# A change to a kernel

A Trainium2 kernel in raw Bass. Each change is traced through the code before it is run; then its result is given, and at the end why.

## The inputs

From the reference program:

~~~python
kernel_name = 'mk_early_fusion_embed_d4_tok_img768_r4_b00562'
~~~

The reference program's inputs, by name, type and shape:

~~~text
x: float32 [16, 3, 84, 84]
x_txt: int32 [16, 77]
L0_tok_conv_w: float32 [192, 3, 16, 16]
L0_tok_conv_b: float32 [192]
L0_tok_pos_table: float32 [1024, 192]
L0_txt_token_embeddings: float32 [50257, 192]
L0_attn_position_embeds: float32 [511, 192]
L0_attn_Wq: float32 [4, 48, 192]
L0_attn_Wk: float32 [4, 48, 192]
L0_attn_bk: float32 [768]
L0_attn_Wv: float32 [4, 48, 48]
L0_attn_bv: float32 [192]
L0_attn_r_kernel: float32 [192, 12, 64]
L0_attn_r_w_bias: float32 [12, 64]
L0_attn_r_r_bias: float32 [12, 64]
L0_attn_Wo: float32 [192, 192]
L0_attn_bo: float32 [192]
L0_attn_gamma: float32 [192]
L0_attn_beta: float32 [192]
L0_ffn_slots: float32 [64, 192]
L0_ffn_scale: float32 [64]
L0_ffn_fc1_weight: float32 [64, 192, 768]
L0_ffn_fc1_bias: float32 [64, 768]
L0_ffn_fc2_weight: float32 [64, 768, 192]
L0_ffn_fc2_bias: float32 [64, 192]
L0_ffn_norm_weight: float32 [192]
L1_attn_ln1_g: float32 [192]
L1_attn_ln1_b: float32 [192]
L1_attn_in_proj_w: float32 [192, 768]
L1_attn_conv_w: float32 [384, 4]
L1_attn_conv_b: float32 [384]
L1_attn_out_proj_w: float32 [384, 192]
L1_attn_ln2_g: float32 [192]
L1_attn_ln2_b: float32 [192]
L1_attn_qkv_w: float32 [192, 576]
L1_attn_qkv_b: float32 [576]
L1_attn_attn_proj_w: float32 [192, 192]
L1_attn_attn_proj_b: float32 [192]
L1_attn_ln3_g: float32 [192]
L1_attn_ln3_b: float32 [192]
L1_attn_ffn1_w: float32 [192, 768]
L1_attn_ffn1_b: float32 [768]
L1_attn_ffn2_w: float32 [768, 192]
L1_attn_ffn2_b: float32 [192]
L1_ffn_router_w: float32 [8, 192]
L1_ffn_w1: float32 [8, 512, 192]
L1_ffn_w2: float32 [8, 192, 512]
L2_attn_w_q: float32 [192, 768]
L2_attn_w_k: float32 [192, 768]
L2_attn_w_v: float32 [192, 768]
L2_attn_w_o: float32 [768, 192]
L2_attn_b_o: float32 [192]
L2_ffn_in_weight: float32 [768, 192]
L2_ffn_in_bias: float32 [768]
L2_ffn_out_weight: float32 [768, 192]
L3_attn_W_qkv: float32 [192, 576]
L3_attn_b_qkv: float32 [576]
L3_ffn_router_w: float32 [8, 192]
L3_ffn_w1: float32 [8, 192, 768]
L3_ffn_b1: float32 [8, 768]
L3_ffn_w2: float32 [8, 768, 192]
L3_ffn_b2: float32 [8, 192]
~~~

## The kernel

This version passes the check below. Parts that the changes do not touch are left out, as marked.

~~~python
from contextlib import ExitStack, contextmanager
import numpy as np
import concourse.bass as bass
from concourse import mybir
F32 = mybir.dt.float32
I32 = mybir.dt.int32
ACT = mybir.ActivationFunctionType
ALU = mybir.AluOpType
AX = mybir.AxisListType
NB = 16
T = 102
NPATCH = 25
D = 192
KD = 96
GB = 4
NG = NB // GB
TG = GB * T
HEADS = 12
HPU = 3
UPB = HEADS // HPU
TU = HPU * T
FF = 768
FT = FF // 128
NSLOT = 64
NE = 8
# ... lines 26 to 29 left out
RING = 4
QUADS = 16
# ... lines 32 to 35 left out
ROUND = 1.5 * 2.0 ** 23
YTC = 3 * NSLOT // 2 * NB + 2 * NB
QRING = 3
TILE = 128
PICKS = 2 * NB
TILES = (2 * NB * T + NE * (TILE - 1)) // TILE
XRING, WRING, YRING, HRING = 7, 5, 4, 2
# ... lines 43 to 48 stand in the diff
W1_LOADS = 6 + 8 + 8
W2_LOADS = 8 + 6
ROW_PARTS = ((0, 96), (96, T))
STORED = NG * 2 * 2 * 16
SBANKS, TBANKS, OBANKS, XBANKS, FBANKS = (0, 1), (2, 3), (4, 5), (6, 7), (2, 3, 6, 7)
class Count:
    def __init__(self, who, notes):
        self.who, self.notes = who, notes
        self.total, self.turn, self.per = {}, {}, {}
# ... lines 58 to 60 left out
    def now(self, name):
        n = self.total.get(name, 0) + self.turn.get(name, 0)
        per = self.per.get(name, 0)
        return n + self.i * per if self.i is not None and per else n
    def one(self, name, by=1):
        self.turn[name] = self.turn.get(name, 0) + by
        return by
    def take(self, name, by=1):
        self.one(name, by)
        return self.now(name)
    def bank(self, banks):
        n = self.turns_of_banks.get(banks, 0)
        self.turns_of_banks[banks] = n + 1
        return banks[n % len(banks)]
    def first_banks(self):
        self.turns_of_banks = {}
# ... lines 77 to 79 left out
        self.turn, self.per, self.turns_of_banks = {}, {}, {}
        self.i = None
    @contextmanager
    def loop(self, engine, times):
        self._settle(1)
        key = (self.who, self.loops)
        self.loops += 1
        self.per = dict(self.notes.get(key, {}))
        with engine.Fori(0, times) as i:
            self.i = i
            yield i
            self.notes[key] = dict(self.turn)
        self._settle(times)
def build(nc, t, out, scratch, flat, notes):
# ... lines 94 to 96 left out
    with ctx:
        def sb(name, shape, dt=F32):
            return ctx.enter_context(nc.sbuf_tensor(name, shape, dt))
        sem = {}
# ... lines 101 to 103 left out
        KZ = sb("KZ", [128, 2, 6, TG])
        KT, HT = KZ[:, 0, :, :], KZ[:, 1, :, :]
        KALL = KZ[:].rearrange("p a k t -> p (a k) t")
# ... lines 107 to 111 left out
        XN = sb("XN", [T, GB, D])
        X1 = sb("X1", [T, GB, D])
        XT = sb("XT", [KD, 2, TG])
        QT = sb("QT", [128, 6, TG])
# ... lines 116 to 129 left out
        second = sb("DW1", [T, GB * NSLOT])
# ... lines 131 to 150 left out
        def load_first(engine, q):
            j, s = q % QRING, RING * q
            rows = t["fc1"][s:s + RING].rearrange("s p k f -> (p k) s f")
            engine.dma_start(FULL[j], rows[0:128]).then_inc(sem[f"fc1_loaded{j}"], 16)
# ... lines 155 to 174 left out
        HG = [flat_ht[:, j * FF:(j + 1) * FF] for j in range(HRING)]
        ONEHOT = flat_kt[0:T, 0:PICKS * TILE // 2].rearrange("p (j s) -> p j s", j=PICKS)
        NAMED = AREA[0:T, 0:PICKS * HALVES].rearrange("p (j n) -> p j n", j=PICKS)
        XS = [V[:].rearrange("p (b d) -> p b d", b=NB), SLOTS[0:T, 0:NB * D].rearrange("p (b d) -> p b d", b=NB)]
# ... lines 179 to 200 left out
        MXU, SMU, RCU = (sb(name, [T, 4, GB]) for name in ("MXU", "SMU", "RCU"))
# ... lines 202 to 264 left out
        g1 = a1(KD, 3, 2)
        b1 = a1(KD, 3, 2)
        wqkv1, wqk1 = a1(KD, 2, 3 * D), a1(KD, 2, 2 * 384)
        bqk1, bv1 = a1(128, 6), a1(T, D)
        wp1, bp1 = a1(128, 3, D), a1(T, D)
# ... lines 270 to 273 left out
        wq2, wk2, wv2 = a2(KD, 2, FF), a2(KD, 2, FF), a2(KD, 2, FF)
        wo2, bo2 = a2(128, 6, D), a2(T, D)
# ... lines 276 to 319 left out
        UNITS = GB * UPB
        STEPS = UNITS + 7
        PROJBANK = OBANKS[1]
        SCORES, VALUES = (SBANKS + XBANKS[:1], SBANKS), (OBANKS[:1] + XBANKS[1:], OBANKS[:1])
# ... lines 324 to 339 left out
        def _(sp):
            at = Count("sp", notes)
            def load(dst, src, name):
                sp.dma_start(dst, src).then_inc(sem[name], at.one(name, 16))
            sp.sem_inc(sem["pr_stored"], at.one("pr_stored", 64))
# ... lines 345 to 352 left out
            for g in range(4):
                rows = slice((g % 2) * 48, (g % 2) * 48 + 48)
# ... lines 355 to 366 left out
            with at.loop(sp, NG) as g:
                for bb in range(GB):
                    here = scratch[bass.ds(g * GB + bb, 1)].rearrange("o t n -> (o t) n")
                    sp.wait_ge(sem["pr_ready"], at.take("pr_ready"))
                    for r0, r1 in ROW_PARTS:
                        sp.dma_start(here[r0:r1], PR[bb % 2][r0:r1].rearrange("p h n -> p (h n)")
                                     ).then_inc(sem["pr_stored"], at.one("pr_stored", 16))
# ... lines 374 to 422 left out
            def load_experts(w1, n):
                sp.wait_ge(sem["experts_known"], at.take("experts_known"))
                for i in range(TILES):
# ... lines 426 to 429 left out
                    rows = w1[bass.ds(e, 1)].rearrange("o p k f -> (o p k) f")
                    all_rows, half_rows = first_weights(r, n)
                    sp.dma_start(all_rows, rows[0:128, 0:n]).then_inc(sem[f"expert_in{r}"], 16)
# ... lines 433 to 438 left out
            def load_outputs():
                for r in range(YRING):
                    sp.wait_ge(sem[f"scattered{r}"], at.take(f"scattered{r}", 16 * len(range(r, TILES, YRING))))
# ... lines 442 to 463 left out
            with at.loop(sp, NG) as g:
                sp.wait_ge(sem["out_ready"], at.take("out_ready"))
                for p0, p1 in ROW_PARTS:
                    sp.dma_start(out[p0:p1, bass.ds(g * GB, GB), :], H[p0:p1, bass.ds(g * GB, GB), :]
                                 ).then_inc(sem["out_stored"], at.one("out_stored", 16))
            sp.wait_ge(sem["out_stored"], 2 * 16 * NG)
        @block.gpsimd
        def _(pool):
            at = Count("pool", notes)
            def step(ins):
                ins.then_inc(sem["pool_step"], at.one("pool_step"))
# ... lines 475 to 495 left out
            def power(half, rows=T, width=GB):
                pool.wait_ge(sem["power_in"], at.take("power_in"))
                pool.tensor_tensor(RS[0:rows, 0:width], VE[0:rows, 0:width], expo[0:rows, half, 0:width],
                                   ALU.pow).then_inc(sem["power_out"], at.one("power_out"))
# ... lines 500 to 503 left out
            def probabilities(powers_behind=()):
                for n in range(UNITS):
# ... lines 506 to 509 left out
                    scale = RCU[:, n % 4, 0:HPU].unsqueeze(2).to_broadcast([T, HPU, T])
                    pool.tensor_tensor(p, p, scale, ALU.mult).then_inc(sem["probs_ready"], 1)
            def dispatch(g):
                for p, n, rows, name in ((CW[g % 2], g % 2, T, "combine_in"), (DP[g % 2], 2 + g % 2, NSLOT, "dispatch_in")):
                    pool.wait_ge(sem["sums_ready"], at.take("sums_ready"))
                    scale = RCU[0:rows, n, 0:GB].unsqueeze(2).to_broadcast([rows, GB, p.shape[2]])
                    pool.tensor_tensor(p, p, scale, ALU.mult).then_inc(sem[name], 1)
            powers(1)
            pool.wait_ge(sem["power_out"], at.now("power_out"))
            for half in range(2):
                pool.memset(KZ[64 - 64 * half:128 - 64 * half, half, :, :], 0.0
                            ).then_inc(sem["halves_cleared"], at.one("halves_cleared"))
# ... lines 522 to 559 left out
            pool.memset(bqk1, 0.0).then_inc(sem["area_cleared"], 1)
# ... lines 561 to 563 left out
            for k in range(2):
                for q in range(2):
                    dst = wqk1[:, k, q * 384:(q + 1) * 384].rearrange("p (j u d) -> p u j d", j=HPU, d=32)
# ... lines 567 to 569 left out
            def gate(place):
                for c in range(CT3):
                    pool.wait_ge(sem["gate_ready"], at.take("gate_ready"))
                    pool.tensor_tensor(QT[:, CT3 * place + c, :], HT[:, c, :], HT[:, 3 + c, :], ALU.mult
                                       ).then_inc(sem["gated"], at.one("gated"))
# ... lines 575 to 585 left out
            pool.memset(KZ[:], 0.0).then_inc(sem["halves_cleared"], at.one("halves_cleared"))
# ... lines 587 to 622 left out
            for r in range(YRING):
                pool.wait_ge(sem[f"scattered{r}"], 16 * len(range(r, TILES, YRING)))
            for half in range(2):
                pool.memset(KZ[64 - 64 * half:128 - 64 * half, half, :, :], 0.0
                            ).then_inc(sem["halves_cleared"], at.one("halves_cleared"))
# ... lines 628 to 634 left out
        def _(dve):
            at = Count("dve", notes)
            tt, ts, stt = dve.tensor_tensor, dve.tensor_scalar, dve.scalar_tensor_tensor
            def step(ins):
                ins.then_inc(sem["vector_step"], at.one("vector_step"))
                dve.wait_ge(sem["vector_step"], at.now("vector_step"))
            def give(ins, name):
                ins.then_inc(sem[name], at.one(name))
            def full(k):
                dve.wait_ge(sem[f"bank_full{k}"], at.take(f"bank_full{k}"))
                return psum[k]
# ... lines 646 to 648 left out
            def free(ins, k):
                ins.then_inc(sem[f"bank_free{k}"], at.one(f"bank_free{k}"))
                dve.wait_ge(sem[f"bank_free{k}"], at.now(f"bank_free{k}"))
# ... lines 652 to 654 left out
            def passed(banks, n=1):
                for _ in range(n):
                    k = at.bank(banks)
                    at.one(f"bank_full{k}")
                    at.one(f"bank_free{k}")
# ... lines 660 to 717 left out
            def inverse_sums(n):
                dve.wait_ge(sem["exp_ready"], at.take("exp_ready"))
                give(dve.reciprocal(RCU[:, n % 4, 0:HPU], SMU[:, n % 4, 0:HPU]), "sums_ready")
                dve.wait_ge(sem["sums_ready"], at.now("sums_ready"))
            def attention(dv, pos, finish, between=None):
                for s in range(STEPS + 1):
                    n = s - 6
                    if 0 <= n < UNITS and av_filled(dv, n % UPB):
                        tile, k = 3 * av_place(dv, HPU * (n % UPB))[3], VALUES[pos][fill_of(dv, n) % len(VALUES[pos])]
                        dve.wait_ge(sem["values_ready"], at.take("values_ready"))
                        src = psum[k][:, 0:3 * T].rearrange("p (k t) -> p k t", k=3)
                        give(dve.tensor_copy(OT[n // UPB % 2][:, tile:tile + 3, :], src), "values_taken")
                        dve.wait_ge(sem["values_taken"], at.now("values_taken"))
                    if s < UNITS:
                        minima(s, pos)
                    if 0 <= s - 1 < UNITS:
                        inverse_sums(s - 1)
                    for bb in range(GB):
                        if s - 1 == proj_step(bb, 2):
                            finish(bb, full(PROJBANK)[0:T, 0:D], PROJBANK)
                    if between:
                        between(s)
            def values(v, dv, bias):
                per = 2 * D // dv
                v5 = by_head(dv)
                for first in range(0, GB * HEADS, per):
                    k = at.bank(OBANKS)
                    src = full(k)[0:T, 0:per * dv].rearrange("p (h d) -> p h d", d=dv)
                    if bias is None:
                        last = dve.tensor_copy(v5[:, first:first + per, 0:dv], src)
                    else:
                        for j in range(per // HEADS):
                            last = tt(v5[:, first + j * HEADS:first + (j + 1) * HEADS, 0:dv],
                                      src[:, j * HEADS:(j + 1) * HEADS, :],
                                      bias.rearrange("p (h d) -> p h d", d=dv), ALU.add)
                    free(last, k)
            def pairs(consume):
                for first in range(0, GB, 2):
                    k = at.bank(OBANKS)
                    o = full(k)
                    last = None
                    for bb in (first, first + 1):
                        last = consume(bb, o[0:T, (bb - first) * D:(bb - first + 1) * D])
                    free(last, k)
            for k in SBANKS + OBANKS:
                dve.sem_inc(sem[f"bank_free{k}"], at.one(f"bank_free{k}"))
            dve.sem_inc(sem["pos_used"], at.one("pos_used"))
# ... lines 765 to 789 left out
            def turn_d(g, first=False):
                dve.wait_ge(sem["power_out"], at.take("power_out"))
                if first:
                    dve.wait_ge(sem["xn_taken"], at.now("xn_ready"))
# ... lines 794 to 799 left out
                dve.wait_ge(sem["xn_ready"], at.now("xn_ready"))
            def lengths_d(g):
                x = XND[g]
                for bb in range(GB):
                    last = dve.tensor_tensor_reduce(out=X1[:, bb, :], in0=x[:, bb, :], in1=x[:, bb, :],
                                                    scale=1.0, scalar=0.0, op0=ALU.mult, op1=ALU.add,
# ... lines 806 to 822 left out
            def turn_a0(g):
                dve.wait_ge(sem["power_out"], at.take("power_out"))
                dve.wait_ge(sem["xn_taken"], at.now("xn_ready"))
# ... lines 826 to 828 left out
                dve.wait_ge(sem["xn_ready"], at.now("xn_ready"))
# ... lines 830 to 916 left out
            def slot_sums(g):
                for n, rows in ((g % 2, T), (2 + g % 2, NSLOT)):
                    dve.wait_ge(sem["exp_ready"], at.take("exp_ready"))
# ... lines 920 to 960 left out
            give(ts(bqk1[:, 0:3], bqk1[:, 0:3], -0.25, None, ALU.mult), "scaled")
            def prepare_c1(g):
                layernorm(h_of(g), a_of(g))
                power(ts(VE[:], MV[:, :, 1], 1.0 + EPS, EPS * EPS, ALU.mult, ALU.add))
                dve.wait_ge(sem["xn_taken"], at.now("xn_ready"))
                for bb in range(GB):
                    last = ts(xn(bb), h_of(g)(bb), MV[:, bb, 0:1], RS[:, bb:bb + 1], ALU.subtract, ALU.mult)
                give(last, "xn_ready")
                dve.wait_ge(sem["xn_ready"], at.now("xn_ready"))
            def convolve(g):
                for c in range(CT3):
                    dve.wait_ge(sem["gated"], at.take("gated"))
                    k = at.bank(SBANKS)
                    src = full(k)[:, 0:TG].rearrange("p (b t) -> p b t", b=GB)
# ... lines 975 to 978 left out
                                 y[:, :, lag:], ALU.mult, ALU.add))
                    give(stt(y[:, :, 3:], src[:, :, :T - 3], cw1[:, c, 0:1], y[:, :, 3:],
                             ALU.mult, ALU.add), "conv_ready")
                    mark(f"bank_free{k}")
            def convolved(g):
                pairs(lambda bb, o: tt(a_of(g)(bb), a_of(g)(bb), o, ALU.add))
            def prepare_a1(g):
# ... lines 986 to 991 stand in the diff
                layernorm(a_of(g), xn, name="xn_ready")
                step(tt(group(XA, g), group(XA, g), spread(bf2), ALU.add))
            def mlp_1(g):
                pairs(lambda bb, o: tt(a_of(g)(bb), a_of(g)(bb), o, ALU.add))
                step(tt(group(H, g), group(H, g), group(XA, g), ALU.add))
            def prepare_h(g):
                layernorm(h_of(g), xn, name="xn_ready")
            def prepare_rows(layer):
                def prepare(g):
                    layernorm(lambda bb: h_of(g)(bb).rearrange("p (k q) -> p k q", k=2),
                              lambda bb: XS[layer][:, g * GB + bb, :].rearrange("p (q k) -> p k q", k=2),
                              name="xn_ready", stats=h_of(g))
# ... lines 1004 to 1008 left out
            with at.loop(dve, NG - 2) as i:
# ... lines 1010 to 1023 left out
            def probabilities():
# ... lines 1025 to 1028 left out
                dve.wait_ge(sem["exp_ready"], at.take("exp_ready"))
# ... lines 1030 to 1054 left out
            def places(between=None):
# ... lines 1056 to 1096 left out
                dve.wait_ge(sem[f"bank_free{k}"], at.now(f"bank_free{k}"))
# ... lines 1098 to 1148 left out
            experts()
            def outputs_loaded(g, layer):
                dve.wait_ge(sem[f"y_loaded{g}"], (layer + 1) * 4 * 16)
            outputs_loaded(0, 0)
            dve.wait_ge(sem["w2_loaded"], 16 * W2_LOADS)
            def prepare_a2(g):
                add_outputs(g)
# ... lines 1156 to 1161 stand in the diff
                pairs(lambda bb, o: tt(h_of(g)(bb), h_of(g)(bb), o, ALU.add))
            def attend_3(g):
                for first in range(0, GB, 2):
                    k = at.bank(OBANKS)
                    o = full(k)
                    for bb in (first, first + 1):
                        last = tt(V[:, bb * D:(bb + 1) * D], o[0:T, (bb - first) * D:(bb - first + 1) * D],
                                  bv3, ALU.add)
                    free(last, k)
                k = at.bank(SBANKS)
                o = full(k)[0:T, 0:TG].rearrange("p (b t) -> p b t", b=GB)
# ... lines 1173 to 1193 left out
        def _(act):
            at = Count("act", notes)
            activation = act.activation
            def give(ins, name):
                ins.then_inc(sem[name], at.one(name))
            def full(k):
                act.wait_ge(sem[f"bank_full{k}"], at.take(f"bank_full{k}"))
                return psum[k]
            def free(ins, k):
                give(ins, f"bank_free{k}")
            def passed(k):
                at.one(f"bank_full{k}")
                at.one(f"bank_free{k}")
# ... lines 1207 to 1215 stand in the diff
                    else:
                        free(activation(dst[:, part, :], src, ACT.Identity, scale=scale[:, part:part + 1],
                                        bias=bias[:, part:part + 1]), k)
            def hidden(tiles, func, bias, src_ready=None):
                for m in range(tiles):
                    k = at.bank(FBANKS)
                    src = full(k)[:, 0:TG]
                    free(activation(HT[:, m, :], src, func, bias=0.0 if bias is None else bias(m)), k)
            def expert_hidden(n, func, bias=None):
                give(activation(amarked[:, 0:1], ident[0:1, 0:1], func), "gelu_loaded")
                act.wait_ge(sem["gelu_loaded"], at.now("gelu_loaded"))
                if bias is not None:
                    act.wait_ge(sem["experts_known"], at.now("experts_known") + 2)
                for i in range(TILES):
                    if bias is not None:
                        e = act.value_load(EXPERTS[0:1, i:i + 1], min_val=0, max_val=NE - 1)
                    for j in range(2):
                        k = at.bank(FBANKS)
                        src = full(k)
                        dst = HG[i % HRING][:, j * (n // 2):(j + 1) * (n // 2)]
                        if bias is None:
                            free(activation(dst, src[:, 0:n // 2], func), k)
                            continue
                        for m in range(n // 2 // 128):
                            c = slice(m * 128, (m + 1) * 128)
                            last = activation(dst[:, c], src[:, c], func,
                                              bias=bias(e, j * (n // 2 // 128) + m))
                        free(last, k)
# ... lines 1244 to 1251 stand in the diff
                        free(activation(PT[s % 2][:, 0:HPU, :], src, ACT.Copy), k)
                    if s < UNITS:
                        k = SCORES[bool(pos)][s % len(SCORES[bool(pos)])]
                        act.wait_ge(sem["probs_in"], at.take("probs_in"))
                        for j in range(HPU):
                            p = PB[s % 4][:, j, :]
                            last = activation(p, p if pos else psum[k][0:T, cols(j)], ACT.Exp, scale=-1.0,
                                              bias=MXU[:, s % 4, j:j + 1], accum_out=SMU[:, s % 4, j:j + 1])
# ... lines 1260 to 1265 stand in the diff
            k = at.bank(XBANKS)
            src = full(k)[0:KD, 0:2 * NSLOT].rearrange("p (k s) -> p k s", k=2)
            free(activation(slT[:], src, ACT.Copy), k)
            act.wait_ge(sem["w0_loaded"], W0_LOADS)
            act.wait_ge(sem["scaled"], 2)
            for p in range(6):
                k = at.bank(TBANKS)
                free(activation(RT[:, p, :], full(k)[:, 0:NREL], ACT.Copy), k)
            with at.loop(act, NG) as g:
                turned(XT)
                def queries(p):
                    k = at.bank(FBANKS)
                    if p in VECTOR_TILES:
                        return passed(k)
                    src = full(k)[:, 0:TG]
                    activation(QT[:, p, :], src, ACT.Identity, scale=-0.125, bias=rw0[:, p:p + 1])
                    free(activation(QR[:, p, :], src, ACT.Identity, scale=-0.125, bias=rr0[:, p:p + 1]), k)
                def keys(p):
                    k = at.bank(FBANKS)
                    if p in VECTOR_TILES:
                        return passed(k)
                    src = full(k)[:, 0:TG]
                    activation(KZ[0:64, 0, p, :], src[0:64], ACT.Identity, bias=bk0[0:64, p:p + 1])
                    free(activation(KZ[64:128, 1, p, :], src[64:128], ACT.Identity, bias=bk0[64:128, p:p + 1]), k)
                def pos_rows(bb, first=0, n=len(POS_PAIRS), banks=XBANKS):
                    if first == 0:
# ... lines 1292 to 1316 left out
            for g in range(NG):
# ... lines 1318 to 1328 left out
                k = at.bank(XBANKS)
# ... lines 1330 to 1332 left out
                activation(YTS[0][:, :, g * GB:(g + 1) * GB], src[0], ACT.Copy)
                free(activation(YTS[1][:, :, g * GB:(g + 1) * GB], src[1], ACT.Copy), k)
            at.first_banks()
            for q in range(QUADS):
# ... lines 1337 to 1339 left out
                ahead = q + QRING - 1
                if QRING <= ahead < QUADS:
                    act.wait_ge(sem[f"fc2_used{ahead % QRING}"], ahead // QRING)
                    load_second(act, ahead)
            for b in range(NB):
                k = at.bank(XBANKS)
                free(activation(Y2[b % 2], full(k)[0:NSLOT, 0:D], ACT.Copy), k)
            act.wait_ge(sem["w1_loaded"], 16 * W1_LOADS)
            act.wait_ge(sem["padded"], 1)
            act.wait_ge(sem["scaled"], 3)
            with at.loop(act, NG) as g:
                turned(XT, g1[:, 0, :], b1[:, 0, :])
                for c in range(CT3):
                    act.wait_ge(sem["gated"], at.take("gated"))
                    k = at.bank(TBANKS)
# ... lines 1355 to 1375 stand in the diff
            def router_inputs():
                for g in range(NG):
                    turned(XT)
            act.wait_ge(sem["attn1_done"], 1)
            router_inputs()
# ... lines 1381 to 1397 stand in the diff
            with at.loop(act, NG) as g:
                turned(XT)
                for dst in range(4):
                    k = at.bank(XBANKS)
                    free(activation((QT, KT)[dst // 2][0:KD, dst % 2, :], full(k)[0:KD, 0:TG], ACT.Identity,
                                    bias=bqk3[:, dst:dst + 1]), k)
            router_inputs()
            exponentials(E1[0], name="exp_ready")
            expert_hidden(FF, ACT.Gelu, lambda e, m: bb1[:, bass.ds(e, 1), m])
        @block.tensor
        def _(pe):
            at = Count("pe", notes)
            def claim(banks, k=None):
                k = at.bank(banks) if k is None else k
                pe.wait_ge(sem[f"bank_free{k}"], at.now(f"bank_full{k}") + 1)
                return k, psum[k]
            def filled(ins, k):
                ins.then_inc(sem[f"bank_full{k}"], at.one(f"bank_full{k}"))
                return k, at.now(f"bank_full{k}")
            def moved(*fillings):
                for k, n in fillings:
                    pe.wait_ge(sem[f"bank_free{k}"], n + 1)
            def product(dst, pieces):
                for n, (lhsT, rhs) in enumerate(pieces):
                    last = pe.matmul(dst, lhsT, rhs, start=n == 0, stop=n == len(pieces) - 1)
                    if n == 0 and len(pieces) > 1:
                        say_taken(last)
                return last
            fresh = []
            def say_taken(ins):
# ... lines 1428 to 1437 stand in the diff
                return out
            def halves(src, bb, part):
                return src[:, bb, part * KD:(part + 1) * KD]
            def in_twos(src, bb, part):
                return src[:, bb, :].rearrange("p (q k) -> p k q", k=2)[:, part, :]
            def xt(x=XN, part_of=halves):
                pe.wait_ge(sem["xn_ready"], at.take("xn_ready"))
                moved(*turn_group(x, part_of))
                fresh.append(True)
            def two(w, n0, n1, x=XT):
                return [(w[:, part, n0:n1], x[:, part, :]) for part in range(2)]
            def token_rows(x, bb, w, n0=0, n1=D):
                return [(x[:, part, cols(bb)], w[:, part, n0:n1]) for part in range(w.shape[1])]
            def pairs(pieces):
                out = []
                for first in range(0, GB, 2):
                    k, p = claim(OBANKS)
                    for bb in (first, first + 1):
                        last = product(p[0:T, (bb - first) * D:(bb - first + 1) * D], pieces(bb))
                    out.append(filled(last, k))
                return out
            def mlp(tiles, w1, x, w2):
                tokens = []
                for m in range(tiles):
                    k, p = claim(FBANKS)
                    last = product(p[:, 0:TG], [(w1[:, part, m * 128:(m + 1) * 128], x(part)) for part in range(2)])
                    tokens.append(filled(last, k))
                for first in range(0, GB, 2):
                    k, p = claim(OBANKS)
                    for bb in (first, first + 1):
                        for m in range(tiles):
                            if bb == 0:
                                moved(tokens[m])
# ... lines 1471 to 1477 stand in the diff
                parts = 3 if dv == 16 else 6
                def taken(f):
                    pe.wait_ge(sem["values_taken"], before + f + 1)
                for s in range(STEPS):
                    if s < UNITS:
                        bb, unit = s // UPB, s % UPB
                        k = banks[s % len(banks)]
                        if s < len(banks):
                            pe.wait_ge(sem[f"bank_free{k}"], at.now(f"bank_full{k}") + 1)
                        else:
                            pe.wait_ge(sem["exp_ready"], at.take("exp_ready"))
                        for j in range(HPU):
                            tile = unit // per_tile * HPU + j
                            last = pe.matmul(psum[k][0:T, cols(j)], QT[:, tile, cols(bb)],
                                             KALL[:, unit % per_tile * (HEADS // per_tile) + tile, cols(bb)],
                                             start=True, stop=True)
                        last.then_inc(sem["scores_ready"], at.one("scores_ready"))
                    for bb in range(GB):
                        for i in range(3):
                            if s != proj_step(bb, i):
                                continue
                            if i == 0:
                                taken(fills(dv) * (bb + 1) - 1)
                                k, p = claim(None, PROJBANK)
                            for m in range(i * parts // 3, (i + 1) * parts // 3):
                                last = pe.matmul(psum[PROJBANK][0:T, 0:D], OT[bb % 2][:, m, :], wo[:, m, :],
                                                 start=m == 0, stop=m == parts - 1)
                            if i == 2:
                                filled(last, PROJBANK)
                    n = s - 5
                    if 0 <= n < UNITS:
                        bb, unit = n // UPB, n % UPB
                        f = fill_of(dv, n)
                        k = places[f % len(places)]
                        if n == 0:
                            moved(*v_moved)
                        moved(pt_moved[n])
                        if f >= len(places) and (unit == 0 or av_filled(dv, unit - 1)):
                            taken(f - len(places))
                        for j in range(HPU):
                            h = HPU * unit + j
                            row, rows, tile, _ = av_place(dv, h)
                            last = pe.matmul(psum[k][row:row + rows, cols(tile)],
                                             by_head(dv)[:, bb * HEADS + h, :], PT[n % 2][:, j, :],
                                             start=True, stop=True)
                        if av_filled(dv, unit):
                            last.then_inc(sem["values_ready"], 1)
                    n = s - 3
                    if 0 <= n < UNITS:
                        pe.wait_ge(sem["probs_ready"], at.take("probs_ready"))
                        k, p = claim(TBANKS)
                        for j in range(HPU):
                            last = pe.transpose(p[0:T, cols(j)], PB[n % 4][:, j, :], ident[0:T, 0:T])
# ... lines 1531 to 1536 stand in the diff
            for g in range(NG):
                k, p = claim(OBANKS)
                for n in range(KP // 128):
                    for j in range(GB):
                        last = pe.matmul(p[32 * j:32 * j + NPATCH, 0:D], patchT[:, n, g * GB + j, :], convT[:, n, :],
                                         start=n == 0, stop=n == KP // 128 - 1)
                f = filled(last, k)
            moved(f)
            pe.wait_ge(sem["constants_ready"], 1)
            pe.wait_ge(sem["xn_ready"], at.take("xn_ready"))
            k, p = claim(XBANKS)
# ... lines 1548 to 1550 left out
            filled(last, k)
            fresh.append(True)
            pe.wait_ge(sem["w0_loaded"], W0_LOADS)
            r_moved = []
            for p6 in range(6):
                k, p = claim(TBANKS)
                r_moved.append(filled(product(p[:, 0:NREL], [(rker[:, part, p6 * 128:(p6 + 1) * 128],
                                                              posT[:, part, :]) for part in range(2)]), k))
            moved(*r_moved[-2:])
            pe.wait_ge(sem["halves_cleared"], at.take("halves_cleared", 2))
            with at.loop(pe, NG) as g:
# ... lines 1562 to 1567 left out
                def pos(bb, first=0, n=len(POS_PAIRS), banks=XBANKS):
# ... lines 1569 to 1586 left out
                v_moved = []
# ... lines 1588 to 1606 left out
            for g in range(NG):
# ... lines 1608 to 1610 left out
                pe.wait_ge(sem[f"bank_free{k}"], at.now(f"bank_full{k}") + 1)
                for bb in range(GB):
                    last = pe.transpose(psum[k][0:NSLOT, cols(bb)], LG4[g % 2][:, bb, :], ident[0:T, 0:T])
                last.then_inc(sem["scores_ready"], at.one("scores_ready"))
# ... lines 1615 to 1640 left out
            pe.wait_ge(sem[f"bank_free{last_bank}"], at.now(f"bank_full{last_bank}") + 1)
            def into_slots(q):
                j = q % QRING
                pe.wait_ge(sem[f"fc1_loaded{j}"], 48 * (q // QRING + 1))
                for c0, c1 in ((0, 512), (512, FF)):
# ... lines 1646 to 1651 left out
                    for r in range(RING):
                        s, rows = RING * q + r, slice(64 * (r % 2), 64 * (r % 2) + 64)
# ... lines 1654 to 1703 left out
            pe.wait_ge(sem[f"bank_free{y_moved[0]}"], at.now(f"bank_full{y_moved[0]}") + 1)
            y2 = {}
            for s in range(NB + 1):
# ... lines 1707 to 1712 left out
                if s >= 1:
# ... lines 1714 to 1720 left out
                    if b % 2:
                        filled(last, kk)
# ... lines 1723 to 1726 left out
            def convolution_in():
                at.first_banks()
                xt()
                for c in range(CT3):
                    k, p = claim(SBANKS)
                    filled(product(p[:, 0:TG], two(win1, c * 128, (c + 1) * 128)), k)
                    k, p = claim(TBANKS)
                    filled(product(p[:, 0:TG], two(win1, INNER + c * 128, INNER + (c + 1) * 128)), k)
            def convolution_out(place):
                pe.wait_ge(sem["gated"], at.take("gated", CT3) + CT3)
                pairs(lambda bb: token_rows(QT[:, CT3 * place:CT3 * place + CT3, :], bb, wout1))
            convolution_in()
            with at.loop(pe, (NG - 2) // 2):
                for place in range(2):
                    convolution_in()
                    convolution_out(place)
            convolution_in()
# ... lines 1744 to 1758 stand in the diff
            def stay_busy(n):
                for _ in range(n):
                    pe.matmul(psum[SBANKS[0]][:, 0:128], ident[:], ident[:], start=True, stop=True)
            def router_inputs(w, layer):
                for g in range(NG):
                    pe.wait_ge(sem["xn_ready"], at.take("xn_ready"))
                    turned = turn_group(XS[layer][:, g * GB:(g + 1) * GB, :], in_twos)
                    stay_busy(3)
                    moved(*turned)
                    fresh.append(True)
                    k, p = claim(OBANKS)
                    for bb in range(GB):
                        last = product(p[0:T, bb * NE:(bb + 1) * NE], token_rows(XT, bb, w, 0, NE))
                    filled(last, k)
                    stay_busy(5)
            def ranks():
                stay_busy(18)
                pe.wait_ge(sem["mask_ready"], at.take("mask_ready"))
                k, p = claim(OBANKS)
                pe.matmul(p[0:T, 0:NE], ones[0:T, 0:T], COUNT, start=True, stop=True)
                filled(pe.matmul(p[0:T, NE:2 * NE], BEFORE, COUNT, start=True, stop=True), k)
                stay_busy(24)
            def tables():
                k, p = claim(OBANKS)
# ... lines 1783 to 1795 left out
            def experts(n, layer):
# ... lines 1797 to 1803 left out
                def turn(i):
                    r = i % XRING
                    pe.wait_ge(sem[f"gathered{r}"], at.take(f"gathered{r}", 16))
                    k, p = claim(SBANKS)
                    say_used(pe.transpose(p[:, 0:TILE], XG[r][:, 0:TILE], ident[:]))
                    turns[i] = filled(pe.transpose(p[:, TILE:2 * TILE], XG[r][:, TILE:2 * TILE], ident[:]), k)
                def first(i):
# ... lines 1811 to 1814 left out
                    banks = [claim(FBANKS) for _ in range(2)]
# ... lines 1816 to 1827 left out
                def second(i):
                    e = pe.value_load(EXPERTS[0:1, i:i + 1], min_val=0, max_val=NE - 1)
                    moved(*hidden[i])
                    k, p = claim(OBANKS)
# ... lines 1832 to 1835 left out
                    filled(last, k)
                turn(0)
                for i in range(TILES + 1):
                    if i < TILES:
                        first(i)
                    if i + 1 < TILES:
                        turn(i + 1)
                    if i >= 1:
                        second(i - 1)
            router_inputs(rt1, 0)
            at.one("exp_ready")
            pe.wait_ge(sem["router_ready"], at.take("router_ready"))
            k, p = claim(OBANKS)
            filled(pe.matmul(p[0:T, 0:NB * NE], ones[0:T, 0:T], E1[0].rearrange("p b e -> p (b e)"),
                             start=True, stop=True), k)
            ranks()
            tables()
# ... lines 1853 to 1872 stand in the diff
            with at.loop(pe, NG) as g:
                xt()
                qk = []
                for dst in range(4):
                    k, p = claim(XBANKS)
                    qk.append(filled(product(p[0:KD, 0:TG], two(wqkv3, dst * KD, (dst + 1) * KD)), k))
                v_moved = pairs(lambda bb: token_rows(XT, bb, wqkv3, 2 * D, 3 * D))
                moved(*qk[-2:])
                k, p = claim(SBANKS)
                for bb in range(GB):
                    last = product(p[0:T, cols(bb)], [(KT[0:KD, part, cols(bb)], QT[0:KD, part, cols(bb)])
                                                      for part in range(2)])
                moved(*v_moved, filled(last, k))
                pairs(lambda bb: [(PT[0][:, bb, :], V[:, bb * D:(bb + 1) * D])])
# ... lines 1887 to 1890 left out
def laid_out(i):
    a = {k: np.asarray(v) for k, v in i.items()}
    rows = lambda v, n=T: np.ascontiguousarray(np.broadcast_to(v, (n,) + v.shape))
# ... lines 1894 to 1965 left out
~~~

## The check

Each version is built for the chip and then run in the instruction-level simulator with its race detector on. The run must end, and the outputs must be finite and agree with the reference within bounds. A version can fail by a data race, a semaphore race, a deadlock, NaN or inf, wrong values, a read of memory that it has not written, or a refusal by the build. The simulator fills memory that was never written with NaN and refuses most reads of bytes that still belong to an earlier tile.

## Change 1, to the kernel above

~~~diff
--- before.py
+++ after.py
@@ -43,6 +43,8 @@
 HALVES = 2 * TILES
 POS_PAIRS = ((0, 1), (3, 4), (2, 6), (5, 9), (7, 8), (10, 11))
 POS_STEPS = (0, 1, 2, 3, 4, 5)
+DRAIN, DRAIN_TILES = 16, {3: {17: (0, 1), 18: (2,), 19: (3,), 20: (4,), 21: (5,)},
+                          6: {17: (0, 1), 18: (2, 3), 19: (4, 5), 20: (6, 7), 21: (8, 9), 22: (10, 11)}}
 VECTOR_TILES = (1, 4)
 MARKS = tuple(range(8))
 W0_LOADS = 16 * (12 + 3 + 7)
@@ -986,6 +988,7 @@
                 layernorm(a_of(g), xn, name="xn_ready")
                 step(tt(group(XA, g), group(XA, g), spread(bp1), ALU.add))
             def attend_1(g):
+                passed(SBANKS, 8)
                 values(V, 16, bv1)
                 attention(16, False, lambda bb, o, k: free(tt(a_of(g)(bb), a_of(g)(bb), o, ALU.add), k))
             def prepare_f1(g):
@@ -1156,6 +1159,7 @@
                 layernorm(h_of(g), xn, name="xn_ready")
                 step(tt(group(H, g), group(H, g), spread(bo2), ALU.add))
             def attend_2(g):
+                passed(SBANKS, 14)
                 values(V, 64, None)
                 attention(64, False, lambda bb, o, k: free(tt(h_of(g)(bb), h_of(g)(bb), o, ALU.add), k))
             def mlp_2(g):
@@ -1207,9 +1211,9 @@
             def mark(name):
                 n = at.bank(MARKS)
                 give(activation(amarked[:, n:n + 1], ident[0:1, 0:1], ACT.Copy), name)
-            def turned(dst, scale=None, bias=None):
+            def turned(dst, scale=None, bias=None, banks=XBANKS):
                 for part in range(2):
-                    k = at.bank(XBANKS)
+                    k = at.bank(banks)
                     src = full(k)[0:KD, 0:TG]
                     if scale is None:
                         free(activation(dst[:, part, :], src, ACT.Copy), k)
@@ -1244,8 +1248,8 @@
             def exponentials(buf, scale=1.0, name="probs_ready"):
                 act.wait_ge(sem["probs_in"], at.take("probs_in"))
                 give(activation(buf, buf, ACT.Exp, scale=scale), name)
-            def attention(pos=None):
-                for s in range(UNITS + 4):
+            def attention(pos=None, beside=None):
+                for s in range(UNITS + (7 if beside else 4)):
                     if 0 <= s - 4 < UNITS:
                         k = at.bank(TBANKS)
                         src = full(k)[0:T, 0:TU].rearrange("p (h t) -> p h t", h=HPU)
@@ -1260,6 +1264,8 @@
                         give(last, "exp_ready")
                     if pos and s in POS_STEPS:
                         pos(2 + POS_STEPS.index(s) // 3, 2 * (POS_STEPS.index(s) % 3), 2)
+                    if beside:
+                        beside(s)
             for k in TBANKS + XBANKS:
                 act.sem_inc(sem[f"bank_free{k}"], 1)
             act.wait_ge(sem["constants_ready"], 1)
@@ -1355,21 +1361,33 @@
                     free(activation(HT[:, 3 + c, :], full(k)[:, 0:TG], ACT.Silu), k)
                     act.wait_ge(sem["conv_ready"], at.take("conv_ready"))
                     give(activation(HT[:, c, :], HT[:, c, :], ACT.Silu), "gate_ready")
-            with at.loop(act, NG) as g:
-                turned(XT, g1[:, 1, :], b1[:, 1, :])
-                for dst in range(3):
-                    k = at.bank(XBANKS)
-                    free(activation(QT[:, dst, :], full(k)[:, 0:TG], ACT.Identity, scale=-0.25,
-                                    bias=bqk1[:, dst:dst + 1]), k)
-                for j in range(3):
-                    k = at.bank(XBANKS)
-                    src = full(k)[:, 0:TG]
-                    for u in range(UPB):
-                        rows = slice(32 * u, 32 * u + 32)
-                        last = activation(KALL[rows, 3 * u + j, :], src[rows], ACT.Identity,
-                                          bias=bqk1[rows, 3 + j:4 + j])
-                    free(last, k)
+            def in_drain(turn, n, tile):
+                def beside(s):
+                    if s == DRAIN:
+                        turn()
+                    for j in DRAIN_TILES[n].get(s, ()):
+                        tile(j)
+                at.first_banks()
+                turn()
+                for j in range(2 * n):
+                    tile(j)
+                with at.loop(act, NG - 1):
+                    attention(beside=beside)
                 attention()
+            def tile_1(j):
+                k = at.bank(SBANKS)
+                src = full(k)[:, 0:TG]
+                if j < 3:
+                    return free(activation(QT[:, j, :], src, ACT.Identity, scale=-0.25, bias=bqk1[:, j:j + 1]), k)
+                for u in range(UPB):
+                    rows = slice(32 * u, 32 * u + 32)
+                    last = activation(KALL[rows, 3 * u + j - 3, :], src[rows], ACT.Identity, bias=bqk1[rows, j:j + 1])
+                free(last, k)
+            def elsewhere(first, second):
+                at.one("bank_full0", first)
+                at.one("bank_full1", second)
+            elsewhere(QUADS + 2 * NG, QUADS + NG)
+            in_drain(lambda: turned(XT, g1[:, 1, :], b1[:, 1, :], SBANKS), 3, tile_1)
             with at.loop(act, NG) as g:
                 turned(XT, g1[:, 2, :], b1[:, 2, :])
                 hidden(FT, ACT.Gelu, lambda m: bf1[:, m:m + 1])
@@ -1381,17 +1399,15 @@
             exponentials(E1[0], name="exp_ready")
             expert_hidden(I1, ACT.Silu)
             act.wait_ge(sem["w2_loaded"], 16 * W2_LOADS)
-            with at.loop(act, NG) as g:
-                turned(XT)
-                for p in range(6):
-                    k = at.bank(XBANKS)
-                    free(activation(QT[:, p, :], full(k)[:, 0:TG], ACT.Copy, scale=-0.125), k)
-                for p in range(6):
-                    k = at.bank(XBANKS)
-                    src = full(k)[:, 0:TG]
-                    activation(KZ[0:64, 0, p, :], src[0:64], ACT.Copy)
-                    free(activation(KZ[64:128, 1, p, :], src[64:128], ACT.Copy), k)
-                attention()
+            def tile_2(j):
+                k = at.bank(SBANKS)
+                src = full(k)[:, 0:TG]
+                if j < 6:
+                    return free(activation(QT[:, j, :], src, ACT.Copy, scale=-0.125), k)
+                activation(KZ[0:64, 0, j - 6, :], src[0:64], ACT.Copy)
+                free(activation(KZ[64:128, 1, j - 6, :], src[64:128], ACT.Copy), k)
+            elsewhere((TILES + 1) // 2, TILES // 2)
+            in_drain(lambda: turned(XT, banks=SBANKS), 6, tile_2)
             with at.loop(act, NG) as g:
                 turned(XT)
                 hidden(FT, ACT.Gelu, lambda m: bi2[:, m:m + 1])
@@ -1428,10 +1444,10 @@
                 if fresh:
                     fresh.clear()
                     ins.then_inc(sem["xn_taken"], 1)
-            def turn_group(src, part_of):
+            def turn_group(src, part_of, banks=XBANKS):
                 out = []
                 for part in range(2):
-                    k, p = claim(XBANKS)
+                    k, p = claim(banks)
                     for bb in range(GB):
                         last = pe.transpose(p[0:KD, cols(bb)], part_of(src, bb, part), ident[0:T, 0:T])
                     out.append(filled(last, k))
@@ -1471,7 +1487,7 @@
                             last = pe.matmul(p[0:T, (bb - first) * D:(bb - first + 1) * D], HT[:, m, cols(bb)],
                                              w2[:, m, 0:D], start=m == 0, stop=m == tiles - 1)
                     filled(last, k)
-            def attention(per_tile, dv, wo, v_moved, pos=None):
+            def attention(per_tile, dv, wo, v_moved, pos=None, beside=None):
                 pt_moved = {}
                 banks, places = SCORES[bool(pos)], VALUES[bool(pos)]
                 before = at.now("values_taken")
@@ -1531,6 +1547,8 @@
                         pt_moved[n] = filled(last, k)
                     if pos and s in POS_STEPS:
                         pos(2 + POS_STEPS.index(s) // 3, 2 * (POS_STEPS.index(s) % 3), 2)
+                    if beside:
+                        beside(s)
                 at.one("values_taken", fills(dv) * GB)
                 at.one("exp_ready", len(banks))
             pe.wait_ge(sem["patches_loaded"], 64)
@@ -1744,15 +1762,40 @@
             convolution_out(0)
             convolution_out(1)
             zeros_there(1)
-            with at.loop(pe, NG) as g:
-                xt()
-                qk = []
-                for dst in range(6):
-                    k, p = claim(XBANKS)
-                    qk.append(filled(product(p[:, 0:TG], two(wqk1, dst * 128, (dst + 1) * 128)), k))
-                v_moved = pairs(lambda bb: token_rows(XT, bb, wqkv1, 2 * D, 3 * D))
-                moved(*qk[-2:])
-                attention(4, 16, wp1, v_moved)
+            def in_drain(n, weights, values, per_tile, dv, wo):
+                def tile(j):
+                    k, p = claim(SBANKS)
+                    filled(product(p[:, 0:TG], weights(j)), k)
+                def turn():
+                    pe.wait_ge(sem["xn_ready"], at.take("xn_ready"))
+                    turned = turn_group(XN, halves, SBANKS)
+                    fresh.append(True)
+                    return turned
+                def ahead():
+                    turned = []
+                    def beside(s):
+                        if s == DRAIN:
+                            pe.wait_ge(sem["exp_ready"], at.now("exp_ready") + len(SCORES[0]))
+                            turned.extend(turn())
+                        for j in DRAIN_TILES[n].get(s, ()):
+                            if j == 0:
+                                moved(*turned)
+                            tile(j)
+                    return beside
+                def front():
+                    v_moved = values()
+                    for k in SBANKS:
+                        pe.wait_ge(sem[f"bank_free{k}"], at.now(f"bank_full{k}") + 1)
+                    return v_moved[-2:]
+                at.first_banks()
+                moved(*turn())
+                for j in range(2 * n):
+                    tile(j)
+                with at.loop(pe, NG - 1):
+                    attention(per_tile, dv, wo, front(), beside=ahead())
+                attention(per_tile, dv, wo, front())
+            in_drain(3, lambda j: two(wqk1, j * 128, (j + 1) * 128),
+                     lambda: pairs(lambda bb: token_rows(XT, bb, wqkv1, 2 * D, 3 * D)), 4, 16, wp1)
             with at.loop(pe, NG) as g:
                 xt()
                 mlp(FT, wf1, lambda part: XT[:, part, :], wf2)
@@ -1853,20 +1896,14 @@
             experts(I1, 0)
             pe.wait_ge(sem["w2_loaded"], 16 * W2_LOADS)
             pe.wait_ge(sem["halves_cleared"], at.take("halves_cleared", 2))
-            with at.loop(pe, NG) as g:
-                xt()
-                qk = []
-                for w in (wq2, wk2):
-                    for p6 in range(6):
-                        k, p = claim(XBANKS)
-                        qk.append(filled(product(p[:, 0:TG], two(w, p6 * 128, (p6 + 1) * 128)), k))
+            def values_2():
                 v_moved = []
                 for bb in range(GB):
                     for c in range(0, FF, 2 * D):
                         k, p = claim(OBANKS)
                         v_moved.append(filled(product(p[0:T, 0:2 * D], token_rows(XT, bb, wv2, c, c + 2 * D)), k))
-                moved(*qk[-2:])
-                attention(2, 64, wo2, v_moved[-2:])
+                return v_moved
+            in_drain(6, lambda j: two((wq2, wk2)[j // 6], j % 6 * 128, (j % 6 + 1) * 128), values_2, 2, 64, wo2)
             with at.loop(pe, NG) as g:
                 xt()
                 mlp(FT, wi2, lambda part: XT[:, part, :], wu2)
~~~

### Trace

1. The hunks in order.
- Constants: `DRAIN = 16` and `DRAIN_TILES` for 3 and 6 tile pairs.
- DVE `attend_1` and `attend_2`: `passed(SBANKS, 8)` and `passed(SBANKS, 14)`, counts only.
- ACT `turned`: takes `banks`.
- ACT `attention`: takes `beside`, with 23 steps instead of 20.
- ACT layers 1 and 2: prologue, a loop of NG-1 = 3, a last attention. `elsewhere` counts bank_full0 and bank_full1. XT, QT and KALL/KZ are written from banks 0 and 1.
- PE `turn_group` takes `banks`; PE `attention` takes `beside`.
- PE layers 1 and 2: `in_drain` with `turn`, `tile`, `front`. It touches xn_ready, xn_taken, exp_ready, bank_free0 and bank_free1.

2. Which banks does attention hold? `SCORES[bool(pos)]` with pos None gives (0, 1, 6), and `VALUES[False]` gives (4, 7). The projection is in 5 and the transposes in 2 and 3. `UNITS` = 16 and `STEPS` = 23, so PE's last score write is at s = 15. The drain steps 16..22 use banks 4, 7, 5, 2, 3 and now 0, 1.

3. Can the turn at s = 16 overwrite scores still being read? Scores take `exp_ready` for s = 3..15, 13 times, and the drain waits `at.now("exp_ready") + len(SCORES[0])`, that is 13 + 3 = 16. All sixteen exponentials are therefore finished. ACT waited on `probs_in` before each, which orders the DVE minima too. Banks 0, 1 and 6 are free. The total after `at.one("exp_ready", len(banks))` is 16 per group, so the loop multiplier agrees.

4. Bank 6 is not counted by bank_free in attention, and XBANKS no longer pass between groups. The next group writes it at s = 2, after the previous drain wait of step 3, so this is ordered. Bank 7 gets fill f = 1 with no `taken`. The last group's `taken(fills(dv) * (bb + 1) - 1)` for bb = 3 waits until every fill is taken, and PE is past it before `front`. For the first group, the last users of bank 7 are `xt()` in the convolution, which ends with `moved`, and in layer 2 the expert hidden tiles, covered by `moved(*hidden[i])`. Closed.

5. Count of fills of banks 0 and 1 as ACT sees them. The convolution resets by `at.first_banks()` and fills 0, 1, 0 per group, giving 8 and 4. `elsewhere` gives 16 + 8 = 24 and 16 + 4 = 20, so the part over `QUADS` must fill each bank once per quad. The bank lines of that part are left out. Layer 1 has 2 + 6 = 8 fills per group, four per bank, in one prologue and three loop turns: 16 per bank. DVE passes 8 four times: 16 per bank.

6. Layer 2: TILES = (3264 + 1016) // 128 = 33. Expert `turn(i)` claims SBANKS once per tile. `_settle` empties `turns_of_banks` after each loop, so tile 0 is in bank 0, giving 17 and 16. `elsewhere((TILES + 1) // 2, TILES // 2)` is 17 and 16. The router and `tables` use XBANKS and OBANKS, and `stay_busy` writes bank 0 without `filled`. Per group 2 + 12 = 14, seven per bank, 28 in all; DVE passes 14 × 4 = 56, 28 per bank. The counts agree.

7. Bank parity: both engines call `at.first_banks()` before the prologue, which consumes 8 or 14 claims. The loop entry settles again and both start at bank 0. In the loop body TBANKS get 16 claims and SBANKS an even number, and every turn begins alike. The final attention starts from an empty table on both engines.

8. Is there a cycle between PE and ACT in the drain? ACT s = 16 copies PT of unit 12, transposed by PE at s = 15, then waits for the turn. PE s = 16 waits only for exponentials finished by ACT s = 15. PE s = 17 needs PT 12 and XT, both from ACT s = 16, then fills tiles 0 and 1. ACT s = 17 copies PT 13, from PE s = 16, before the tiles. PE s = 18 in layer 2 claims bank 0 for tile 2 after ACT s = 17 freed tile 0. At s = 20 PE uses PT 15, copied at ACT s = 19. At the last, s = 22, tiles 10 and 11 meet ACT's range(23). PE step s needs ACT steps up to s-1, and ACT step s needs PE steps up to s. No cycle.

9. Overwrite of operands. XT is written by ACT after bank_full of the turn, which PE completes after the values product of `front`; the Trainium skill's TensorE page states that matmuls start and complete in program order. QT and KALL are written after a tile fill at s ≥ 17, past the scores of s = 15. The drain's values and projection read V, PT and OT. XT has its own `sb`. Nothing live is lost.

10. Are the new QT and keys complete before the next scores? `front` waits both SBANKS at `bank_full + 1`, covering the last tile in each bank; earlier ones were covered by claims. `moved(*v_moved)` before n = 0 still covers V through banks 4 and 5, and layer 2's eight fills end on both.

11. xn_taken: `turn` appends to `fresh`. The attention matmuls call `pe.matmul` directly, so the next `product` with two pieces is tile 0, which increments once. Four turns give four increments, as before. At s = 17 it follows the transposes on the same queue.

12. Can PE wait for xn_ready at s = 16 while DVE waits inside attend(g)? That needs DVE to prepare g + 1 after attend(g). The driver around `with at.loop(dve, NG - 2) as i` is left out. A trip count of NG - 2 with separate `prepare` and work functions fits preparing ahead. So does PE's `convolution_in()` issued for g + 1 before `convolution_out` of g, where xn_ready of g + 1 is likewise needed first. The printed lines support no deadlock, but this stays the main risk.

13. Semaphore mixing: bank_free0 now has ACT increments after DVE ones. Each claim waits for every earlier release, and ACT's release follows a later fill, so no wait can be met by the wrong increment.

14. Contents of tiles: `KALL[rows, 3 * u + j - 3, :]` with `bqk1[rows, j:j + 1]` for j = 3..5 equals the former 3u + j with 3 + j. Layer 2 `(wq2, wk2)[j // 6]` with KZ index j - 6 matches. The zero halves are awaited by `zeros_there(1)` and `halves_cleared` before the prologue. The operands have the same engines and memories as before.

15. Forecast: a pass. The riskiest new access is PE's transposes into banks 0 and 1 at s = 16, closed by `pe.wait_ge(sem["exp_ready"], at.now("exp_ready") + len(SCORES[0]))`. Residual risk lies in the left-out DVE driver (deadlock) and the left-out bank lines of step 5 (counts).

Verdict before the run: it passes the check (chance of passing: 82 in 100).

### Result

The version passed the check. It also gave the right result on a Trainium2 chip.

## Why change 1 passed

A near version failed with a data race:

~~~text
RaceCondition: Single-core race (core 0)
WRITE(QT) without proper synchronization with prior op READ(QT) which is PE instruction #2151, but this WRITE is only synchronized with PE instructions through #2150.
Prior Instruction I-13446 :  PE Matmult wait:S[bank_free4]>=31 out=[dt.float32@bank4_set:[[512, 102], [1, 192]]] in=[dt.float32@AREA_set+4800:[[13620, 128], [1, 192]], dt.float32@QT_set:[[2448, 128], [1, 102]]] start_tensor_calc=True stop_tensor_calc=False tile_size=(128, 128) tile_position=(0, 0) 
[cut]
~~~

From that version to this one:

~~~diff
--- before.py
+++ after.py
@@ -1384,4 +1384,8 @@
                     last = activation(KALL[rows, 3 * u + j - 3, :], src[rows], ACT.Identity, bias=bqk1[rows, j:j + 1])
                 free(last, k)
+            def elsewhere(first, second):
+                at.one("bank_full0", first)
+                at.one("bank_full1", second)
+            elsewhere(QUADS + 2 * NG, QUADS + NG)
             in_drain(lambda: turned(XT, g1[:, 1, :], b1[:, 1, :], SBANKS), 3, tile_1)
             with at.loop(act, NG) as g:
@@ -1403,4 +1407,5 @@
                 activation(KZ[0:64, 0, j - 6, :], src[0:64], ACT.Copy)
                 free(activation(KZ[64:128, 1, j - 6, :], src[64:128], ACT.Copy), k)
+            elsewhere((TILES + 1) // 2, TILES // 2)
             in_drain(lambda: turned(XT, banks=SBANKS), 6, tile_2)
             with at.loop(act, NG) as g:
~~~

The easiest place to break is the hand-over of banks 0 and 1 from DVE to ACT. ACT's `full(k)` waits for its own running count of `bank_full{k}`. In the convolution those banks are consumed by DVE, so ACT's count stays behind. `elsewhere(QUADS + 2 * NG, QUADS + NG)` adds 24 and 20. For layer 2, `elsewhere((TILES + 1) // 2, TILES // 2)` adds 17 and 16. Each ACT wait then names the fill just made. PE fills tile 0 after `convolution_out(1)`, and the Trainium skill's TensorE page says matmuls start and complete in program order.

The near version lacks both calls. In layer 1 its prologue waits are 24 and 20 too low, while ACT takes only four fills of each bank there, so fills made earlier already satisfy them. The message names a PE read of `QT_set` with a weight in `AREA_set`, 192 columns, into bank 4. This matches `convolution_out`'s product of `QT` with `wout1`. The unordered write is likely `tile_1`'s `activation(QT[:, j, :], ...)`; the message does not print that instruction. The deciding rule comes from the code: a wait on an absolute count orders a consumer only if the count includes fills consumed by other engines. The missing layer 2 call alone was not run.

The trace in hindsight. The forecast was right. Step 5 decided it, with step 6 for layer 2: 16 + 8 = 24, 16 + 4 = 20, and 17 and 16 for 33 tiles. Step 8 says too much with "waits only for exponentials": at s = 16 PE also waits for the copy of PT 11 from ACT s = 15, for `probs_ready` and for `xn_ready`. None of these needs a later ACT step. Step 9 tested QT overwrites only for the drain (`past the scores of s = 15`). The prologue's write over the QT that `convolution_out` still reads, which is the near version's race, was never named; the counts of step 5 close it. Steps 5 and 12 rested on left-out lines: the bank lines behind the per-quad fills and the DVE driver. The pass settles that the driver does not deadlock and supports the per-quad counts.

To carry over. When a PSUM bank passes to a consumer that waits on its own absolute count, check that the count includes every fill other engines consumed, and check the first write after the hand-over against the previous phase's reads.
